# Two of the four layer norms in the attention phase (the inner norm that produces `h1`, and the norm before the expert block that produces `xn`) move from VectorE to ScalarE

A Trainium2 kernel in raw Bass, reviewed for correctness before it was run.

## The reference

~~~python
import numpy as np
import jax
import jax.numpy as jnp
def _softmax(x, axis=-1):
    return jax.nn.softmax(x, axis=axis)
def _gelu(x):
    return jax.nn.gelu(x, approximate=True)
def _silu(x):
    return jax.nn.silu(x)
def _sigmoid(x):
    return jax.nn.sigmoid(x)
def _layernorm(x, axis=-1, eps=1e-05):
    m = jnp.mean(x, axis=axis, keepdims=True)
    v = jnp.var(x, axis=axis, keepdims=True)
    return (x - m) / jnp.sqrt(v + eps)
def _scatter_add(tgt, idx, src, axis=0):
    return tgt.at[idx].add(src)
def _segment_sum(src, seg, n):
    return jax.ops.segment_sum(src, seg, n)
kernel_name = 'mk_sandwich_d1_jaxref_r4_c9ff54'
def setup_inputs(seed: int=0):
    np.random.seed(seed)
    _w = jnp.asarray
    def _L0_attn_setup():
        import jax, jax.numpy as jnp
        import numpy as np
        DIM = 256
        D_STATE = 16
        D_CONV = 4
        EXPAND = 2
        D_INNER = EXPAND * DIM
        BATCH = 4
        SEQ = 512
        def _reference_tuple_inner(x, in_proj_w, conv_w, x_proj_w, dt_proj_w, dt_proj_b, A_log, D, out_proj_w, norm_w, norm_b):
            Bsz, L, _ = x.shape
            shortcut = x
            mu = jnp.mean(x, axis=-1, keepdims=True)
            var = jnp.var(x, axis=-1, keepdims=True)
            h = (x - mu) / jnp.sqrt(var + 1e-05) * norm_w + norm_b
            h = h @ in_proj_w.T
            hp = jnp.pad(h, ((0, 0), (D_CONV - 1, 0), (0, 0)))
            h_conv = sum((hp[:, k:k + L, :] * conv_w[:, k] for k in range(D_CONV)))
            h = jax.nn.silu(h_conv)
            proj = h @ x_proj_w.T
            dt_in = proj[..., :1]
            B_param = proj[..., 1:1 + D_STATE]
            C_param = proj[..., 1 + D_STATE:]
            dt = jax.nn.softplus(dt_in @ dt_proj_w.T + dt_proj_b)
            A = -jnp.exp(A_log)
            def step(state, inp):
                dt_t, B_t, C_t, x_t = inp
                state = jnp.exp(A[None] * dt_t[:, :, None]) * state + B_t[:, None, :] * x_t[:, :, None]
                y = jnp.einsum('bnd,bd->bn', state, C_t) + D * x_t
                return (state, y)
            init = jnp.zeros((Bsz, D_INNER, D_STATE), x.dtype)
            xs = (jnp.swapaxes(dt, 0, 1), jnp.swapaxes(B_param, 0, 1), jnp.swapaxes(C_param, 0, 1), jnp.swapaxes(h, 0, 1))
            state, ys = jax.lax.scan(step, init, xs)
            y = jnp.swapaxes(ys, 0, 1)
            out = jax.nn.silu(y) @ out_proj_w.T + shortcut
            return (out, state)
        key = jax.random.key(seed)
        ks = jax.random.split(key, 9)
        n = lambda i, shape, scale=0.02: jax.random.normal(ks[i], shape, jnp.float32) * scale
        return {'x': jax.random.normal(ks[0], (BATCH, SEQ, DIM), jnp.float32), 'in_proj_w': n(1, (D_INNER, DIM)), 'conv_w': n(2, (D_INNER, D_CONV), 0.1), 'x_proj_w': n(3, (2 * D_STATE + 1, D_INNER)), 'dt_proj_w': n(4, (D_INNER, 1), 1.0), 'dt_proj_b': n(5, (D_INNER,), 0.1), 'A_log': jax.random.normal(ks[6], (D_INNER, D_STATE), jnp.float32), 'D': jnp.ones((D_INNER,), jnp.float32), 'out_proj_w': n(7, (DIM, D_INNER)), 'norm_w': jnp.ones((DIM,), jnp.float32), 'norm_b': jnp.zeros((DIM,), jnp.float32)}
    _L0_attn_in = _L0_attn_setup()
    def _L0_ffn_setup():
        import jax, jax.numpy as jnp
        import numpy as np
        H = 256
        I = 512
        E = 8
        B, S = (2, 256)
        def _swiglu(x, wg, wu, wd):
            return jax.nn.silu(x @ wg) * (x @ wu) @ wd
        key = jax.random.key(seed)
        ks = jax.random.split(key, 8)
        sc_h = 1.0 / np.sqrt(H)
        sc_i = 1.0 / np.sqrt(I)
        return {'hidden_states': jax.random.normal(ks[0], (B, S, H), jnp.float32), 'gate_w': jax.random.normal(ks[1], (H, E), jnp.float32) * sc_h, 'sh_gate': jax.random.normal(ks[2], (H, I), jnp.float32) * sc_h, 'sh_up': jax.random.normal(ks[3], (H, I), jnp.float32) * sc_h, 'sh_down': jax.random.normal(ks[4], (I, H), jnp.float32) * sc_i, 'rt_gate': jax.random.normal(ks[5], (E, H, I), jnp.float32) * sc_h, 'rt_up': jax.random.normal(ks[6], (E, H, I), jnp.float32) * sc_h, 'rt_down': jax.random.normal(ks[7], (E, I, H), jnp.float32) * sc_i}
    _L0_ffn_in = _L0_ffn_setup()
    _d = {'L0_attn_x': _L0_attn_in['x'], 'L0_attn_in_proj_w': _L0_attn_in['in_proj_w'], 'L0_attn_conv_w': _L0_attn_in['conv_w'], 'L0_attn_x_proj_w': _L0_attn_in['x_proj_w'], 'L0_attn_dt_proj_w': _L0_attn_in['dt_proj_w'], 'L0_attn_dt_proj_b': _L0_attn_in['dt_proj_b'], 'L0_attn_A_log': _L0_attn_in['A_log'], 'L0_attn_D': _L0_attn_in['D'], 'L0_attn_out_proj_w': _L0_attn_in['out_proj_w'], 'L0_attn_norm_w': _L0_attn_in['norm_w'], 'L0_attn_norm_b': _L0_attn_in['norm_b'], 'L0_ffn_gate_w': _L0_ffn_in['gate_w'], 'L0_ffn_sh_gate': _L0_ffn_in['sh_gate'], 'L0_ffn_sh_up': _L0_ffn_in['sh_up'], 'L0_ffn_sh_down': _L0_ffn_in['sh_down'], 'L0_ffn_rt_gate': _L0_ffn_in['rt_gate'], 'L0_ffn_rt_up': _L0_ffn_in['rt_up'], 'L0_ffn_rt_down': _L0_ffn_in['rt_down']}
    _x0 = _d['L0_attn_x']
    _d['L0_attn_x'] = jax.random.normal(jax.random.fold_in(jax.random.key(seed), 1), (8, 512, 256), dtype=_x0.dtype)
    del _x0
    return _d
def reference(L0_attn_x, L0_attn_in_proj_w, L0_attn_conv_w, L0_attn_x_proj_w, L0_attn_dt_proj_w, L0_attn_dt_proj_b, L0_attn_A_log, L0_attn_D, L0_attn_out_proj_w, L0_attn_norm_w, L0_attn_norm_b, L0_ffn_gate_w, L0_ffn_sh_gate, L0_ffn_sh_up, L0_ffn_sh_down, L0_ffn_rt_gate, L0_ffn_rt_up, L0_ffn_rt_down):
    def _L0_attn_ref(x, in_proj_w, conv_w, x_proj_w, dt_proj_w, dt_proj_b, A_log, D, out_proj_w, norm_w, norm_b):
        import jax, jax.numpy as jnp
        import numpy as np
        DIM = 256
        D_STATE = 16
        D_CONV = 4
        EXPAND = 2
        D_INNER = EXPAND * DIM
        BATCH = 4
        SEQ = 512
        def _reference_tuple_inner(x, in_proj_w, conv_w, x_proj_w, dt_proj_w, dt_proj_b, A_log, D, out_proj_w, norm_w, norm_b):
            Bsz, L, _ = x.shape
            shortcut = x
            mu = jnp.mean(x, axis=-1, keepdims=True)
            var = jnp.var(x, axis=-1, keepdims=True)
            h = (x - mu) / jnp.sqrt(var + 1e-05) * norm_w + norm_b
            h = h @ in_proj_w.T
            hp = jnp.pad(h, ((0, 0), (D_CONV - 1, 0), (0, 0)))
            h_conv = sum((hp[:, k:k + L, :] * conv_w[:, k] for k in range(D_CONV)))
            h = jax.nn.silu(h_conv)
            proj = h @ x_proj_w.T
            dt_in = proj[..., :1]
            B_param = proj[..., 1:1 + D_STATE]
            C_param = proj[..., 1 + D_STATE:]
            dt = jax.nn.softplus(dt_in @ dt_proj_w.T + dt_proj_b)
            A = -jnp.exp(A_log)
            def step(state, inp):
                dt_t, B_t, C_t, x_t = inp
                state = jnp.exp(A[None] * dt_t[:, :, None]) * state + B_t[:, None, :] * x_t[:, :, None]
                y = jnp.einsum('bnd,bd->bn', state, C_t) + D * x_t
                return (state, y)
            init = jnp.zeros((Bsz, D_INNER, D_STATE), x.dtype)
            xs = (jnp.swapaxes(dt, 0, 1), jnp.swapaxes(B_param, 0, 1), jnp.swapaxes(C_param, 0, 1), jnp.swapaxes(h, 0, 1))
            state, ys = jax.lax.scan(step, init, xs)
            y = jnp.swapaxes(ys, 0, 1)
            out = jax.nn.silu(y) @ out_proj_w.T + shortcut
            return (out, state)
        return _reference_tuple_inner(x, in_proj_w, conv_w, x_proj_w, dt_proj_w, dt_proj_b, A_log, D, out_proj_w, norm_w, norm_b)[0]
    def _L0_ffn_ref(hidden_states, gate_w, sh_gate, sh_up, sh_down, rt_gate, rt_up, rt_down):
        import jax, jax.numpy as jnp
        import numpy as np
        H = 256
        I = 512
        E = 8
        B, S = (2, 256)
        def _swiglu(x, wg, wu, wd):
            return jax.nn.silu(x @ wg) * (x @ wu) @ wd
        b, s, h = hidden_states.shape
        x = hidden_states.reshape(-1, h)
        logits = x @ gate_w
        top_val = jnp.max(logits, axis=-1, keepdims=True)
        top_id = jnp.argmax(logits, axis=-1)
        score = jax.nn.sigmoid(top_val)
        xs = x * score
        g = jnp.einsum('th,ehi->eti', xs, rt_gate)
        u = jnp.einsum('th,ehi->eti', xs, rt_up)
        act = jax.nn.silu(g) * u
        y = jnp.einsum('eti,eih->eth', act, rt_down)
        onehot = jax.nn.one_hot(top_id, E, dtype=x.dtype)
        routed = jnp.einsum('eth,te->th', y, onehot)
        shared = _swiglu(x, sh_gate, sh_up, sh_down)
        return (shared + routed).reshape(b, s, h)
    x = L0_attn_x
    x = x + _layernorm(_L0_attn_ref(_layernorm(x, axis=-1), L0_attn_in_proj_w, L0_attn_conv_w, L0_attn_x_proj_w, L0_attn_dt_proj_w, L0_attn_dt_proj_b, L0_attn_A_log, L0_attn_D, L0_attn_out_proj_w, L0_attn_norm_w, L0_attn_norm_b), axis=-1)
    x = x + _layernorm(_L0_ffn_ref(_layernorm(x, axis=-1), L0_ffn_gate_w, L0_ffn_sh_gate, L0_ffn_sh_up, L0_ffn_sh_down, L0_ffn_rt_gate, L0_ffn_rt_up, L0_ffn_rt_down), axis=-1)
    return x
_drawn_inputs = setup_inputs
def setup_inputs(seed=0):
    import zlib
    import numpy as np
    out = dict(_drawn_inputs(seed))
    spreads = {'L0_attn_D': (1.0, 0.6), 'L0_attn_norm_w': (1.0, 0.6), 'L0_attn_norm_b': (0.0, 0.8)}
    factors = {'L0_attn_in_proj_w': 5.254,
     'L0_attn_conv_w': 3.771,
     'L0_attn_x_proj_w': 8.0,
     'L0_attn_dt_proj_w': 8.0,
     'L0_attn_dt_proj_b': 8.0,
     'L0_attn_A_log': 8.0,
     'L0_attn_out_proj_w': 4.832}
    for name, (base, spread) in spreads.items():
        noise = np.random.default_rng([zlib.crc32(name.encode()), seed]).standard_normal(out[name].shape)
        drawn = base * np.exp(spread * noise) if base else spread * noise
        out[name] = jnp.asarray(drawn.astype(out[name].dtype))
    for name, factor in factors.items():
        out[name] = (out[name] * factor).astype(out[name].dtype)
    return out
~~~

## The kernel before

This version passed the check below.

Parts that the change does not touch are left out, as marked.

~~~python
from contextlib import ExitStack
import numpy as np
import concourse.bass as bass
from concourse import mybir
from concourse.alu_op_type import AluOpType as ALU
F32 = mybir.dt.float32
BF16 = mybir.dt.bfloat16
I32 = mybir.dt.int32
U32 = mybir.dt.uint32
ACT = mybir.ActivationFunctionType
AX = mybir.AxisListType
P = 128
EPS = 1e-5
HALF_ROOT = float(np.sqrt(0.5))
LN_MARGIN = 2e-9
def build(nc, x, winT, conv_w, xprojT, dt_w, dt_b, A_log, D, woutT, norm_w, norm_b,
          gate_w, sh_gate, sh_up, sh_down, rt_gate, rt_up, rt_down, out):
    NB, L, DIM = x.shape
    DIN = winT.shape[1]
    N = A_log.shape[1]
    TAPS = conv_w.shape[1]
    KC = DIM // P
    C = DIN // P
    J = L // P
    NT = NB * J
    TOK = NB * L
    E, _, FF = rt_gate.shape
    FC = FF // P
    SLOT_TILES = (TOK + E * (P - 1)) // P
    CL = C * L
    RING = 4
    FRING = 8
    G3 = 2 * N
    x1_d = nc.dram_tensor("x1_rows", (TOK, DIM), F32).ap()
    xn_d = nc.dram_tensor("xn_rows", (TOK, DIM), F32).ap()
    xnT_d = nc.dram_tensor("xn_columns", (NB, P, KC * L), F32).ap()
    xs_d = nc.dram_tensor("slot_in", (SLOT_TILES * P, DIM), F32).ap()
    y_d = nc.dram_tensor("slot_out", (SLOT_TILES * P, DIM), F32).ap()
    ctx = ExitStack()
    with ctx:
        def sb(name, shape, dt=F32, where=ctx):
            return where.enter_context(nc.sbuf_tensor(name, shape, dt))
        def sem(name):
            return ctx.enter_context(nc.semaphore(name))
        ps = [ctx.enter_context(nc.psum_tensor(f"bank{i}", [P, 512], F32)) for i in range(4, 8)]
        psY = ctx.enter_context(nc.psum_tensor("psY", [P, C, L], F32))
        psB, psC, psF, psG = ps
        ident = sb("ident", [P, P])
        logits = sb("logits", [P, NT, E])
        epsc = sb("epsc", [P, 1])
        mone = sb("mone", [P, 1])
        zrow = sb("zrow", [P, DIM])
        carrier = sb("carrier", [P, 1])
        A = ExitStack()
        ctx.enter_context(A)
        win = sb("win", [P, KC, DIN], where=A)
        cw = sb("cw", [P, C, TAPS], where=A)
        xp = sb("xp", [P, C, 1 + G3], where=A)
        w_dt = sb("w_dt", [P, C, P], where=A)
        w_bc = sb("w_bc", [P, C, 4, G3], where=A)
        dtw = sb("dtw", [P, C], where=A)
        dtb = sb("dtb", [P, C], where=A)
        alog = sb("alog", [P, C, N], where=A)
        aneg = sb("aneg", [P, C, N], where=A)
        dcol = sb("dcol", [P, C], where=A)
        wout = sb("wout", [P, C, DIM], where=A)
        nw = sb("nw", [P, KC], where=A)
        nb_ = sb("nb", [P, KC], where=A)
        gw = sb("gw", [P, KC, E], where=A)
        sel_f = sb("sel_f", [P, G3], where=A)
        sel = sb("sel", [P, G3], BF16, where=A)
        decay = [sb(f"decay{i}", [P, C, L], where=A) for i in range(RING)]
        st = [sb(f"state{i}", [P, C, L], where=A) for i in range(RING)]
        dt = [sb(f"dt{i}", [P, C, L], where=A) for i in range(2)]
        xh = [sb(f"xh{i}", [P, C, L], where=A) for i in range(2)]
        acc = sb("acc", [P, C, L], where=A)
        tmp = sb("tmp", [P, C, L], where=A)
        yv = sb("yv", [P, C, L], where=A)
        sq = sb("sq", [P, C, L], where=A)
        bbc = [sb(f"bbc{i}", [P, L], where=A) for i in range(RING)]
        parts = [sb(f"parts{i}", [P, L], BF16, where=A) for i in range(2)]
        rest = sb("rest", [P, L], where=A)
        xin = sb("xin", [P, J, DIM], where=A)
        xres = sb("xres", [P, J, DIM], where=A)
        h0 = [sb(f"h0_{i}", [P, J, DIM], where=A) for i in range(2)]
        h1 = sb("h1", [P, J, DIM], where=A)
        hT = sb("hT", [P, KC, L], where=A)
        ao = h1
        x1 = sb("x1", [P, J, DIM], where=A)
        xn = sb("xn", [P, J, DIM], where=A)
        xnTb = sb("xnTb", [P, KC, L], where=A)
        bst = [sb(f"bst{i}", [P, J, 6], where=A) for i in range(4)]
        mv = [sb(f"mv{i}", [P, J, 2], where=A) for i in range(4)]
        lnv = [sb(f"lnv{i}", [P, J], where=A) for i in range(4)]
        rstd = [sb(f"rstd{i}", [P, J], where=A) for i in range(4)]
        A.close()
        M = ctx.enter_context(ExitStack())
        WG = ExitStack()
        ctx.enter_context(WG)
        wg = sb("wg", [P, E, KC, FF], where=WG)
        WG.close()
        HALF = NT // 2
        fx1 = sb("fx1", [P, HALF, DIM], where=M)
        sb("wg_rest", [P, E * KC * FF - HALF * DIM], where=M)
        wu = sb("wu", [P, E, KC, FF], where=M)
        wd = sb("wd", [P, E, FC, DIM], where=M)
        SH = ExitStack()
        ctx.enter_context(SH)
        shg = sb("shg", [P, KC, FF], where=SH)
        shu = sb("shu", [P, KC, FF], where=SH)
        shd = sb("shd", [P, FC, DIM], where=SH)
        xg = [sb("xg0", [P, KC, L], where=SH)]
        SH.close()
        fx0 = sb("fx0", [P, HALF, DIM], where=M)
        ysh = sb("ysh", [P, NT, DIM], where=M)
        sg = [sb(f"sg{i}", [P, FF], where=M) for i in range(2)]
        xg.append(sb("xg1", [P, KC, L], where=M))
        xsl = [sb(f"xsl{i}", [P, DIM], where=M) for i in range(2)]
        xsT = [sb(f"xsT{i}", [P, KC, P], where=M) for i in range(2)]
        MS = ExitStack()
        ctx.enter_context(MS)
        actS = [sb(f"actS{i}", [P, FC, L], where=MS) for i in range(2)]
        MS.close()
        actN = [sb(f"actN{i}", [P, FF], where=M) for i in range(2)]
        actT = [sb(f"actT{i}", [P, FC, P], where=M) for i in range(2)]
        yo = [sb(f"yo{i}", [P, DIM], where=M) for i in range(2)]
        fy = [sb(f"fy{i}", [P, 2, DIM], where=M) for i in range(FRING)]
        R = ctx.enter_context(ExitStack())
        rt = {n: sb(n, [P, NT, E], where=R) for n in ("oh", "cnt", "incl", "q")}
        iotaE = sb("iotaE", [P, E], where=R)
        iotaEi = sb("iotaEi", [P, E], I32, where=R)
        iotaJ = sb("iotaJ", [1, SLOT_TILES], where=R)
        iotaJi = sb("iotaJi", [1, SLOT_TILES], I32, where=R)
        mx = sb("mx", [P, NT], where=R)
        mn = sb("mn", [P, NT], where=R)
        score = sb("score", [P, NT], where=R)
        slotf = sb("slotf", [P, NT], where=R)
        slot = sb("slot", [P, NT], I32, where=R)
# ... lines 139 to 172 left out
        sf = sem("scalar_chain")
        mv_ready = [sem(f"mv_ready{i}") for i in range(4)]
        rs_ready = [sem(f"rs_ready{i}") for i in range(4)]
        h0_ready = sem("h0_ready")
        h1_ready = sem("h1_ready")
        h1T_ready = sem("h1T_ready")
        hT_ready = sem("hT_ready")
        inproj_ready = sem("inproj_ready")
# ... lines 181 to 195 left out
        x1_ready = sem("x1_ready")
        xn_ready = sem("xn_ready")
        xnT_ready = sem("xnT_ready")
        xnT_copied = sem("xnT_copied")
# ... lines 200 to 242 left out
        NCONST = 11
# ... lines 244 to 250 left out
        def pick(v, i):
            return v[bass.ds(i, 1)].rearrange("a p c -> p (a c)") if len(v.shape) == 3 else \
                v[bass.ds(i, 1)].rearrange("a p j c -> p (a j) c")
        block = ctx.enter_context(nc.Block())
        @block.sync
        def _(sp):
            sp.dma_start(xin[:], xb_v[0]).then_inc(x_loaded, 16)
            for dst, src in (
                (win, winT.rearrange("(k p) n -> p k n", p=P)),
                (cw, conv_w.rearrange("(c p) k -> p c k", p=P)),
# ... lines 261 to 269 left out
            ):
                sp.dma_start(dst[:], src).then_inc(consts, 16)
            sp.wait_ge(zeroed, 1)
            sp.dma_start(xs_d.rearrange("(t p) c -> p t c", p=P),
                         zrow[:].unsqueeze(1).broadcast_to([P, SLOT_TILES, DIM])).then_inc(slots_zeroed, 16)
            def back_dma(b):
# ... lines 276 to 281 left out
                sp.wait_ge(x1_ready, b + 1)
                sp.dma_start(pick(x1b_v, b), x1[:]).then_inc(x1_stored, 16)
                sp.wait_ge(xn_ready, b + 1)
                sp.dma_start(pick(xnb_v, b), xn[:]).then_inc(xn_stored, 16)
                sp.wait_ge(xnT_copied, b + 1)
                sp.dma_start(xnT_d[bass.ds(b, 1)].rearrange("a p c -> p (a c)"),
# ... lines 288 to 302 left out
            sp.wait_ge(logit_kept, NB)
            for dst, src in ((shg, sh_gate), (shu, sh_up), (shd, sh_down)):
                sp.dma_start(dst[:], src.rearrange("(k p) n -> p k n", p=P)).then_inc(sh_loaded, 16)
            for g in (0, 1):
                sp.dma_start(xg[g][:].rearrange("p k t -> p (k t)"), xnT_d[g]).then_inc(xg_loaded[g], 16)
# ... lines 308 to 321 left out
            load_slots(1, 1)
            def load_residual(dst, h):
                for g in range(NB // 2):
                    rows = slice((h * NB // 2 + g) * J, (h * NB // 2 + g + 1) * J)
                    sp.dma_start(dst[:, g * J:(g + 1) * J, :], x1t_v[:, rows, :]).then_inc(f_loaded[h], 16)
            sp.wait_ge(s_down, 2 * NB)
            load_residual(fx0, 0)
# ... lines 329 to 337 left out
            load_residual(fx1, 1)
            def store_out(q, i, src, first):
                sp.wait_ge(f_ready, q + 1)
                sp.dma_start(outp_v[bass.ds(q, 1)].rearrange("a p h c -> p (a h) c"),
                             src[:, bass.ds(2 * (q - first), 2), :]).then_inc(f_stored[i], 16)
            NQ = NT // 2
            for h, src in enumerate((fx0, fx1)):
                with sp.Fori(h * NQ // 2, (h + 1) * NQ // 2 - 1, 2) as q:
                    for i in range(2):
                        store_out(q + i, i, src, h * NQ // 2)
            sp.wait_ge(f_stored[0], 16 * (NQ // 2))
            sp.wait_ge(f_stored[1], 16 * (NQ // 2))
# ... lines 350 to 390 left out
            nc.gpsimd.memset(onesT[:], 1.0)
            nc.gpsimd.memset(upper[:], 1.0).then_inc(iotas, 1)
            pool.wait_ge(iotas, 1)
            nc.gpsimd.affine_select(out=upper[:], in_=upper[:], compare_op=ALU.is_gt, fill=0.0, base=0,
                                    pattern=[[1, P]], channel_multiplier=-1).then_inc(iotas, 1)
            pool.wait_ge(score_ready, 1)
            pool.wait_ge(slot_ready, 1)
            pool.wait_ge(slots_zeroed, 16)
            for b in range(NB):
                pool.wait_ge(xrow_loaded[b % 2], 16 * (b // 2 + 1))
                nc.gpsimd.tensor_tensor(xrow[b % 2][:], xrow[b % 2][:],
                                        score[:, b * J:(b + 1) * J].unsqueeze(2).broadcast_to([P, J, DIM]),
                                        ALU.mult).then_inc(xrow_scaled, 1)
                pool.wait_ge(xrow_scaled, b + 1)
                for j in range(J):
                    t = b * J + j
                    nc.gpsimd.indirect_dma_start(
                        out=xs_d, out_offset=bass.IndirectOffsetOnAxis(slot[:, t:t + 1].bitcast(U32), 0),
                        in_=xrow[b % 2][:, j, :], in_offset=None).then_inc(scattered[b % 2], 16)
            pool.wait_ge(yo_stored[0], 16 * ((SLOT_TILES + 1) // 2))
            pool.wait_ge(yo_stored[1], 16 * (SLOT_TILES // 2))
            for t in range(NT):
                q = t // 2
                if t % 2 == 0 and q >= FRING:
                    pool.wait_ge(f_ready, q - FRING + 1)
                nc.gpsimd.indirect_dma_start(
                    out=fy[q % FRING][:, t % 2, :], out_offset=None, in_=y_d,
                    in_offset=bass.IndirectOffsetOnAxis(slot[:, t:t + 1].bitcast(U32), 0),
                ).then_inc(gathered[q % FRING], 16)
        @block.scalar
        def _(act):
            def ln_exp_tables():
                nc.scalar.preload_act_table_set("natural_log_exp_and_others")
            ln_exp_tables()
            act.wait_ge(consts, 16 * NCONST)
            nc.scalar.activation(alog[:], alog[:], ACT.Exp).then_inc(aexp, 1)
            act.wait_ge(setup, 1)
            def inv_std(i, b):
                act.wait_ge(mv_ready[i], b + 1)
                nc.scalar.activation(lnv[i][:], mv[i][:, :, 1], ACT.Ln, bias=epsc[:]).then_inc(rs_ready[i], 1)
                act.wait_ge(rs_ready[i], 2 * b + 1)
                nc.scalar.activation(rstd[i][:], lnv[i][:], ACT.Exp, scale=-0.5).then_inc(rs_ready[i], 1)
            def front(f, par, slot_):
                first = isinstance(f, int) and f == 0
                if slot_ == 2:
                    inv_std(0, f)
                if slot_ == 4:
                    inv_std(1, f)
                if slot_ == 5:
                    for k in range(KC):
                        act.wait_ge(h1T_ready, KC * f + k + 1)
                        if k == 0 and not first:
                            act.wait_ge(inproj_ready, C * f)
                        last = nc.scalar.activation(hT[:, k], (psF, psG)[k][:], ACT.Identity,
                                                    scale=nw[:, k:k + 1], bias=nb_[:, k:k + 1])
                    last.then_inc(hT_ready, 1)
                if slot_ in (6, 7):
                    for c in (0, 1) if slot_ == 6 else (2, 3):
                        act.wait_ge(inproj_ready, C * f + c + 1)
                        if c == 0 and not first:
                            act.wait_ge(dt_ready, f)
                        nc.scalar.activation(acc[:, c], (psF, psG)[c % 2][:], ACT.Identity,
                                             scale=cw[:, c, TAPS - 1:TAPS])
                        nc.scalar.activation(sq[:, c], (psF, psG)[c % 2][:], ACT.Identity).then_inc(tap_done, 1)
                if slot_ == 9:
                    act.wait_ge(conv_done, C * (f + 1))
                    if not (isinstance(f, int) and f < 2):
                        act.wait_ge(yv_done, f - 1)
                    nc.scalar.activation(xh[par][:], acc[:], ACT.Silu).then_inc(xh_ready, 1)
                    ln_exp_tables()
                if slot_ == 10:
                    act.wait_ge(dtin_ready, f + 1)
                    act.wait_ge(xh_ready, f + 1)
                    for c in range(C):
                        last = nc.scalar.activation(acc[:, c], psF[:], ACT.Identity,
                                                    scale=dtw[:, c:c + 1], bias=dtb[:, c:c + 1])
                    last.then_inc(z_done, 1)
                    act.wait_ge(z_done, f + 1)
                    nc.scalar.activation(tmp[:], acc[:], ACT.Abs).then_inc(sf, 1)
                    act.wait_ge(sf, 4 * f + 1)
                    nc.scalar.activation(tmp[:], tmp[:], ACT.Exp, scale=-1.0).then_inc(sf, 1)
                if slot_ == 11:
                    act.wait_ge(sf, 4 * f + 2)
                    nc.scalar.activation(sq[:], tmp[:], ACT.Square, scale=HALF_ROOT).then_inc(sq_ready, 1)
                    if not (isinstance(f, int) and f < 2):
                        act.wait_ge(oproj_ready, 2 * f - 2)
                    nc.scalar.activation(yv[:], tmp[:], ACT.Identity, bias=1.0).then_inc(sf, 1)
                if slot_ == 12:
                    act.wait_ge(sf, 4 * f + 3)
                    nc.scalar.activation(yv[:], yv[:], ACT.Identity, bias=mone[:]).then_inc(sf, 1)
                    act.wait_ge(sf, 4 * f + 4)
                    nc.scalar.activation(dt[par][:], yv[:], ACT.Ln, bias=1.0).then_inc(soft_ready, 1)
            def back(b, slot_):
                if slot_ == 1:
                    act.wait_ge(yv_done, b + 1)
                    nc.scalar.activation(yv[:], yv[:], ACT.Silu).then_inc(ys_ready, 1)
                    ln_exp_tables()
                if slot_ == 4:
                    inv_std(2, b)
                if slot_ == 5:
                    inv_std(3, b)
                if slot_ == 8:
                    for k in range(KC):
                        act.wait_ge(xnT_ready, KC * b + k + 1)
                        last = nc.scalar.activation(xnTb[:, k], (psF, psG)[k][:], ACT.Identity)
                    last.then_inc(xnT_copied, 1)
            def copy_b(n, r):
                act.wait_ge(b_bcast, n + 1)
                if not (isinstance(n, int) and n < RING):
                    act.wait_ge(bx_ready, n - RING + 1)
                nc.scalar.activation(bbc[r][:], psB[:], ACT.Identity).then_inc(b_copied, 1)
            def decays(n, par, d):
                if not (isinstance(n, int) and n < RING):
                    act.wait_ge(scanned, n - RING + 1)
                for c in range(C):
                    e = nc.scalar.activation(decay[d % RING][:, c, 1:L], dt[par][:, c, 1:L], ACT.Exp,
                                             scale=aneg[:, c, d:d + 1])
                e.then_inc(decay_ready, 1)
            def iteration(i, par, do_front, do_back, last):
                for d in range(N):
                    n = i * N + d
                    if d == N - 1 and not last:
                        act.wait_ge(dt_ready, i + 2)
                    if not (last and d == N - 1):
                        decays(n + 1, par if d < N - 1 else 1 - par, (d + 1) % N)
                    if not (last and d >= N - 2):
                        copy_b(n + 2, (d + 2) % RING)
                    if do_back:
                        back(i - 1, d)
                    if do_front:
                        front(i + 1, 1 - par, d)
            for s in range(N):
                front(0, 0, s)
            copy_b(0, 0)
            copy_b(1, 1)
            act.wait_ge(dt_ready, 1)
            decays(0, 0, 0)
            iteration(0, 0, True, False, False)
            with act.Fori(1, NB - 2, 2) as i:
                iteration(i, 1, True, True, False)
                iteration(i + 1, 0, True, True, False)
            iteration(NB - 1, 1, False, True, True)
            for s in range(N):
# ... lines 534 to 542 left out
            def sh_keep(g):
                for h in range(2):
                    act.wait_ge(s_down, 2 * g + h + 1)
                    nc.scalar.activation(ysh[:, bass.ds(g * J + 2 * h, 2), :].rearrange("p a c -> p (a c)"),
                                         (psF, psG)[h][:], ACT.Identity).then_inc(s_kept, 1)
            for c in range(FC):
                sh_silu(0, c)
# ... lines 550 to 574 left out
            def rt_out(s, i):
                act.wait_ge(r_down, s + 1)
                if not (isinstance(s, int) and s < 2):
                    act.wait_ge(yo_stored[i], (s - i) * 8)
                nc.scalar.activation(yo[i][:], (psF, psG)[i][:, 0:DIM], ACT.Identity).then_inc(yo_ready, 1)
                act.wait_ge(yo_ready, s + 1)
                act.dma_start(pick(yt_v, s), yo[i][:]).then_inc(yo_stored[i], 16)
# ... lines 582 to 597 left out
            def fin(q, i):
                act.wait_ge(f_mv, q + 1)
                nc.scalar.activation(fln[i][:], fmv[i][:, :, 1], ACT.Ln, bias=epsc[:])
                nc.scalar.activation(fnm[i][:], fmv[i][:, :, 0], ACT.Identity, scale=-1.0).then_inc(f_rs, 1)
                act.wait_ge(f_rs, 3 * q + 1)
                nc.scalar.activation(frs[i][:], fln[i][:], ACT.Exp, scale=-0.5).then_inc(f_rs, 1)
                act.wait_ge(f_rs, 3 * q + 2)
                for h in range(2):
                    last = nc.scalar.activation(fnm[i][:, h:h + 1], fnm[i][:, h:h + 1], ACT.Identity,
                                                scale=frs[i][:, h:h + 1])
                last.then_inc(f_rs, 1)
                act.wait_ge(f_rs, 3 * q + 3)
                for h in range(2):
                    last = nc.scalar.activation(fy[i][:, h, :], fy[i][:, h, :], ACT.Identity,
                                                scale=frs[i][:, h:h + 1], bias=fnm[i][:, h:h + 1])
                last.then_inc(f_normed, 1)
            with act.Fori(0, NT // 2 - FRING + 1, FRING) as q:
                for i in range(FRING):
                    fin(q + i, i)
        VF_PER = 10
        VB_PER = 3
        @block.vector
        def _(dve):
            nc.vector.memset(epsc[:], EPS)
            nc.vector.memset(mone[:], -1.0)
            for i in range(RING):
# ... lines 624 to 626 left out
            for g in range(4):
                nc.vector.tensor_copy(w_bc[:, :, g, :], xp[:, :, 1:1 + G3])
            dve.wait_ge(ident_made, 2)
            nc.vector.tensor_tensor(sel_f[:], ident[:, 0:G3], ident[:, 64:64 + G3], ALU.add).then_inc(vf, 1)
            dve.wait_ge(vf, 1)
            nc.vector.tensor_tensor(sel[:], sel_f[:], ident[:, 96:96 + G3], ALU.add)
            dve.wait_ge(aexp, 1)
            nc.vector.tensor_scalar(aneg[:], alog[:], -1.0, None, ALU.mult).then_inc(setup, 1)
            VF0 = 1
            class Chain:
                def __init__(self, s, per, base):
                    self.s, self.per, self.base, self.n = s, per, base, 0
                def link(self, b, ins):
                    self.n += 1
                    ins.then_inc(self.s, 1)
                    dve.wait_ge(self.s, b * self.per + self.base + (self.n - 1) % self.per + 1)
            cf = Chain(vf, VF_PER, VF0)
            cb = Chain(vb, VB_PER, 0)
            def stats(i, chain, b, src):
                for j in range(J):
                    last = nc.vector.bn_stats(out=bst[i][:, j, :], in_=src[:, j, :])
                chain.link(b, last)
                nc.vector.memset(carrier[:], 0.0)
                for j in range(J):
                    last = nc.vector.bn_aggr(out=mv[i][:, j, :], in_=bst[i][:, j, :])
                last.then_inc(mv_ready[i], 1)
            def normed(i, b, dst, src):
                dve.wait_ge(rs_ready[i], 2 * (b + 1))
                dve.wait_ge(mv_ready[i], b + 1)
                for j in range(J):
                    last = nc.vector.tensor_scalar(dst[:, j, :], src[:, j, :], mv[i][:, j, 0:1],
                                                   rstd[i][:, j:j + 1], ALU.subtract, ALU.mult)
                return last
            def front(f, par, slot_):
                first = isinstance(f, int) and f == 0
                if slot_ == 1:
                    dve.wait_ge(x_loaded, 16 * (f + 1))
                    stats(0, cf, f, xin)
                if slot_ == 3:
                    normed(0, f, h0[par], xin).then_inc(h0_ready, 1)
                    dve.wait_ge(h0_ready, f + 1)
                    stats(1, cf, f, h0[par])
                if slot_ == 4:
                    if not first:
                        dve.wait_ge(h1T_ready, KC * f)
                    normed(1, f, h1, h0[par]).then_inc(h1_ready, 1)
                if slot_ in (7, 8):
                    pair = (0, 1) if slot_ == 7 else (2, 3)
                    dve.wait_ge(tap_done, C * f + pair[1] + 1)
                    for s in range(1, TAPS):
                        for c in pair:
                            last = nc.vector.scalar_tensor_tensor(
                                out=acc[:, c, s:L], in0=sq[:, c, 0:L - s],
                                scalar=cw[:, c, TAPS - 1 - s:TAPS - s], in1=acc[:, c, s:L],
                                op0=ALU.mult, op1=ALU.add)
                            if s == TAPS - 1:
                                last.then_inc(conv_done, 1)
                        if s < TAPS - 1:
                            cf.link(f, last)
                if slot_ == 12:
                    dve.wait_ge(proj_ready, f + 1)
                    cf.link(f, nc.vector.tensor_copy(parts[par][:], psG[:]))
                    last = nc.vector.tensor_tensor(rest[64:P], psG[64:P, :], parts[par][64:P], ALU.subtract)
                    cf.link(f, last)
                    nc.vector.tensor_copy(parts[par][64:P], rest[64:P]).then_inc(parts_ready, 1)
                    dve.wait_ge(parts_ready, 2 * f + 1)
                    nc.vector.tensor_tensor(parts[par][96:P], rest[96:P], parts[par][96:P],
                                            ALU.subtract).then_inc(parts_ready, 1)
                if slot_ == 14:
                    dve.wait_ge(loss_ready, f + 1)
                    dve.wait_ge(sq_ready, f + 1)
                    cf.link(f, nc.vector.scalar_tensor_tensor(out=yv[:], in0=yv[:], scalar=LN_MARGIN, in1=sq[:],
                                                              op0=ALU.add, op1=ALU.min))
                    cf.link(f, nc.vector.tensor_tensor(tmp[:], tmp[:], yv[:], ALU.subtract))
                    nc.vector.scalar_tensor_tensor(out=dt[par][:], in0=acc[:], scalar=0.0, in1=tmp[:],
                                                   op0=ALU.max, op1=ALU.add).then_inc(dt_ready, 1)
            def back(b, par, slot_):
                if slot_ == 0:
                    dve.wait_ge(summed, N * (b + 1))
                    for c in range(C):
                        last = nc.vector.scalar_tensor_tensor(out=yv[:, c], in0=xh[par][:, c],
                                                              scalar=dcol[:, c:c + 1], in1=psY[:, c],
                                                              op0=ALU.mult, op1=ALU.add)
                    last.then_inc(yv_done, 1)
                if slot_ == 3:
                    for h in range(2):
                        dve.wait_ge(oproj_ready, 2 * b + h + 1)
                        last = nc.vector.tensor_tensor(ao[:, 2 * h:2 * h + 2].rearrange("p a c -> p (a c)"),
                                                       (psF, psG)[h][:],
                                                       h0[par][:, 2 * h:2 * h + 2].rearrange("p a c -> p (a c)"),
                                                       ALU.add)
                    last.then_inc(ao_done, 1)
                    dve.wait_ge(ao_done, b + 1)
                    stats(2, cb, b, ao)
                if slot_ == 4:
                    dve.wait_ge(xres_loaded, 16 * (b + 1))
                    cb.link(b, normed(2, b, x1, ao))
                    nc.vector.tensor_tensor(x1[:], x1[:], xres[:], ALU.add).then_inc(x1_ready, 1)
                    dve.wait_ge(x1_ready, b + 1)
                    stats(3, cb, b, x1)
                if slot_ == 5:
                    normed(3, b, xn, x1).then_inc(xn_ready, 1)
                if slot_ == 9:
                    dve.wait_ge(logit_ready, b + 1)
                    nc.vector.tensor_copy(logits[:, bass.ds(b * J, J), :].rearrange("p j e -> p (j e)"),
                                          psF[:, 0:J * E]).then_inc(logit_kept, 1)
            def beside(i, par, do_front, do_back, d):
                if do_back:
                    back(i - 1, 1 - par, d)
                if do_front:
                    front(i + 1, 1 - par, d)
            def iteration(i, par, do_front, do_back):
                for d in range(N):
                    n = i * N + d
                    dve.wait_ge(decay_ready, n + 1)
                    dve.wait_ge(bx_ready, n + 1)
                    w = st[d % RING]
                    nc.vector.tensor_tensor_scan(w[:].rearrange("p c t -> p (c t)"),
                                                 decay[d % RING][:].rearrange("p c t -> p (c t)"),
                                                 w[:].rearrange("p c t -> p (c t)"),
                                                 0.0, ALU.mult, ALU.add).then_inc(scanned, 1)
                    late = d in (0, 3)
                    if not late:
                        beside(i, par, do_front, do_back, d)
                    dve.wait_ge(c_bcast, n + 1)
                    dve.wait_ge(scanned, n + 1)
                    nc.vector.tensor_tensor(w[:], w[:],
                                            psC[:].unsqueeze(1).broadcast_to([P, C, L]),
                                            ALU.mult).then_inc(weighted, 1)
                    if late:
                        beside(i, par, do_front, do_back, d)
            for s in range(N):
                front(0, 0, s)
            iteration(0, 0, True, False)
            with dve.Fori(1, NB - 2, 2) as i:
                iteration(i, 1, True, True)
                iteration(i + 1, 0, True, True)
            iteration(NB - 1, 1, False, True)
            for s in range(N):
                back(NB - 1, 1, s)
            rn = [0]
            def link(ins):
                rn[0] += 1
                ins.then_inc(rc, 1)
                dve.wait_ge(rc, rn[0])
            def bt(a):
                return a.unsqueeze(2).broadcast_to([P, NT, E])
            def be(a):
                return a.unsqueeze(1).broadcast_to([P, NT, E])
            oh, cnt, incl, q = rt["oh"], rt["cnt"], rt["incl"], rt["q"]
            dve.wait_ge(iotas, 2)
# ... lines 778 to 836 left out
            S = SLOT_TILES
# ... lines 838 to 856 left out
            def fin_sum(q, i):
# ... lines 858 to 867 left out
                last.then_inc(f_mv, 1)
            def fin_out(q, i, dst, first):
                dve.wait_ge(f_normed, q + 1)
                pair = dst[:, bass.ds(2 * (q - first), 2), :]
                nc.vector.tensor_tensor(pair, fy[i][:], pair, ALU.add).then_inc(f_ready, 1)
            NQ = NT // 2
            LAG = 2
# ... lines 875 to 884 left out
        def _(pe):
            pe.wait_ge(ident_made, 2)
            pe.wait_ge(consts, 16 * NCONST)
            pe.wait_ge(setup, 1)
            def bcast_row(dst, par, r):
                return nc.tensor.matmul(dst[:], sel[:, r:r + 1].broadcast_to([P, P]), parts[par][:],
                                        start=True, stop=True)
            def front(f, par, slot_):
                first = isinstance(f, int) and f == 0
                if slot_ == 4:
                    pe.wait_ge(h1_ready, f + 1)
                    if not first:
                        pe.wait_ge(z_done, f)
                        pe.wait_ge(parts_ready, 2 * f)
                    if not (isinstance(f, int) and f < 2):
                        pe.wait_ge(ao_done, f - 1)
                    for k in range(KC):
                        for j in range(J):
                            last = nc.tensor.transpose((psF, psG)[k][:, j * P:(j + 1) * P],
                                                       h1[:, j, k * P:(k + 1) * P], ident[:])
                        last.then_inc(h1T_ready, 1)
                if slot_ in (5, 6):
                    pe.wait_ge(hT_ready, f + 1)
# ... lines 908 to 926 left out
            def back(b, slot_, fronts):
# ... lines 928 to 941 left out
                if slot_ == 7:
                    pe.wait_ge(xn_ready, b + 1)
                    if isinstance(fronts, int) and fronts == NB:
                        pe.wait_ge(ao_done, b + 1)
                    else:
                        pe.wait_ge(tap_done, C * (fronts + 1))
                    for k in range(KC):
                        for j in range(J):
                            last = nc.tensor.transpose((psF, psG)[k][:, j * P:(j + 1) * P],
                                                       xn[:, j, k * P:(k + 1) * P], ident[:])
                        last.then_inc(xnT_ready, 1)
                if slot_ == 8:
# ... lines 954 to 1063 left out
            S = SLOT_TILES
# ... lines 1065 to 1090 left out
def kernel(**inputs):
    import concourse.bacc as _bacc
    from concourse.bass_utils import run_bass_kernel_spmd as _run
    def given(name, transposed=False):
        a = np.asarray(inputs[name])
        return np.ascontiguousarray(a.T if transposed else a)
    def columns(name):
        return np.ascontiguousarray(np.asarray(inputs[name]).reshape(-1, P).T)
    data = {
        "x": given("L0_attn_x"),
# ... lines 1101 to 1119 left out
    args = [nc.dram_tensor(f"in_{n}", a.shape, mybir.dt.from_np(a.dtype), kind="ExternalInput").ap()
            for n, a in data.items()]
    res = nc.dram_tensor("result", data["x"].shape, F32, kind="ExternalOutput").ap()
    build(nc, *args, res)
    r = _run(nc, [{f"in_{n}": a for n, a in data.items()}], core_ids=[0])
    return r.results[0]["result"]
~~~

## The change

The version takes load off VectorE during the scan loop by having ScalarE apply norms 1 and 3. A new `normed` in the scalar block computes `rstd` from the variance, forms `-mean * rstd` in a small tile `nmr`, and writes `rstd * x - mean * rstd` with one Identity activation per 256-column row. VectorE still produces the statistics, and the consumers still wait on `h1_ready` and `xn_ready`. Norms 0 and 2 keep the old split, with ScalarE computing `rstd` and VectorE applying it.

~~~diff
--- before.py
+++ after.py
@@ -92,8 +92,9 @@
         bst = [sb(f"bst{i}", [P, J, 6], where=A) for i in range(4)]
         mv = [sb(f"mv{i}", [P, J, 2], where=A) for i in range(4)]
         lnv = [sb(f"lnv{i}", [P, J], where=A) for i in range(4)]
         rstd = [sb(f"rstd{i}", [P, J], where=A) for i in range(4)]
+        nmr = {i: sb(f"nmr{i}", [P, J], where=A) for i in (1, 3)}
         A.close()
         M = ctx.enter_context(ExitStack())
         WG = ExitStack()
         ctx.enter_context(WG)
@@ -429,14 +430,32 @@
                 act.wait_ge(mv_ready[i], b + 1)
                 nc.scalar.activation(lnv[i][:], mv[i][:, :, 1], ACT.Ln, bias=epsc[:]).then_inc(rs_ready[i], 1)
                 act.wait_ge(rs_ready[i], 2 * b + 1)
                 nc.scalar.activation(rstd[i][:], lnv[i][:], ACT.Exp, scale=-0.5).then_inc(rs_ready[i], 1)
+            def normed(i, b, dst, src):
+                act.wait_ge(mv_ready[i], b + 1)
+                nc.scalar.activation(lnv[i][:], mv[i][:, :, 1], ACT.Ln, bias=epsc[:])
+                nc.scalar.activation(nmr[i][:], mv[i][:, :, 0], ACT.Identity, scale=-1.0).then_inc(rs_ready[i], 1)
+                act.wait_ge(rs_ready[i], 3 * b + 1)
+                nc.scalar.activation(rstd[i][:], lnv[i][:], ACT.Exp, scale=-0.5).then_inc(rs_ready[i], 1)
+                act.wait_ge(rs_ready[i], 3 * b + 2)
+                for j in range(J):
+                    last = nc.scalar.activation(nmr[i][:, j:j + 1], nmr[i][:, j:j + 1], ACT.Identity,
+                                                scale=rstd[i][:, j:j + 1])
+                last.then_inc(rs_ready[i], 1)
+                act.wait_ge(rs_ready[i], 3 * b + 3)
+                for j in range(J):
+                    last = nc.scalar.activation(dst[:, j, :], src[:, j, :], ACT.Identity,
+                                                scale=rstd[i][:, j:j + 1], bias=nmr[i][:, j:j + 1])
+                return last
             def front(f, par, slot_):
                 first = isinstance(f, int) and f == 0
                 if slot_ == 2:
                     inv_std(0, f)
                 if slot_ == 4:
-                    inv_std(1, f)
+                    if not first:
+                        act.wait_ge(h1T_ready, KC * f)
+                    normed(1, f, h1, h0[par]).then_inc(h1_ready, 1)
                 if slot_ == 5:
                     for k in range(KC):
                         act.wait_ge(h1T_ready, KC * f + k + 1)
                         if k == 0 and not first:
@@ -487,9 +506,9 @@
                     ln_exp_tables()
                 if slot_ == 4:
                     inv_std(2, b)
                 if slot_ == 5:
-                    inv_std(3, b)
+                    normed(3, b, xn, x1).then_inc(xn_ready, 1)
                 if slot_ == 8:
                     for k in range(KC):
                         act.wait_ge(xnT_ready, KC * b + k + 1)
                         last = nc.scalar.activation(xnTb[:, k], (psF, psG)[k][:], ACT.Identity)
@@ -665,12 +684,8 @@
                 if slot_ == 3:
                     normed(0, f, h0[par], xin).then_inc(h0_ready, 1)
                     dve.wait_ge(h0_ready, f + 1)
                     stats(1, cf, f, h0[par])
-                if slot_ == 4:
-                    if not first:
-                        dve.wait_ge(h1T_ready, KC * f)
-                    normed(1, f, h1, h0[par]).then_inc(h1_ready, 1)
                 if slot_ in (7, 8):
                     pair = (0, 1) if slot_ == 7 else (2, 3)
                     dve.wait_ge(tap_done, C * f + pair[1] + 1)
                     for s in range(1, TAPS):
@@ -723,10 +738,8 @@
                     cb.link(b, normed(2, b, x1, ao))
                     nc.vector.tensor_tensor(x1[:], x1[:], xres[:], ALU.add).then_inc(x1_ready, 1)
                     dve.wait_ge(x1_ready, b + 1)
                     stats(3, cb, b, x1)
-                if slot_ == 5:
-                    normed(3, b, xn, x1).then_inc(xn_ready, 1)
                 if slot_ == 9:
                     dve.wait_ge(logit_ready, b + 1)
                     nc.vector.tensor_copy(logits[:, bass.ds(b * J, J), :].rearrange("p j e -> p (j e)"),
                                           psF[:, 0:J * E]).then_inc(logit_kept, 1)
~~~

## The check

The check is the build for the chip, then a run in the instruction-level simulator with its race detector on. The run must end, and the outputs must be finite and agree with the reference within bounds. The ways it can end:

A. it passes
B. a data race: two accesses to the same memory (SBUF, PSUM or DRAM) that nothing orders, a PSUM bank conflict among them
C. a semaphore race: a wait that different increments can meet, or an increment or clear that is not ordered with a wait and can change what the wait sees
D. deadlock or hang: instructions wait on each other for ever, whether the build finds the cycle, the simulator stops, or the run times out
E. NaN or inf turns up in an output or on the way
F. wrong values: finite, but they differ from the reference by more than the check allows
G. a read of memory that was never written or still holds another tile's data, or an access out of bounds
H. the build refuses the kernel: no space, an operand or instruction that the hardware rules do not allow, or a check of the builder such as low-precision accumulation
I. the chip stops the program with an error

## The review, before the run

**Semaphore counts.** `rs_ready[1]` and `rs_ready[3]` now rise three times per trip, and the waits are `3 * b + 1`, `+ 2` and `+ 3`. Only ScalarE increments or reads them now, because the two VectorE `normed` calls that waited for `2 * (b + 1)` are gone. `rs_ready[0]` and `rs_ready[2]` stay at two per trip. `h1_ready` and `xn_ready` still rise once per trip. The removed calls were not chain links, so `VF_PER = 10` (2 stats + 4 conv + 2 + 2) and `VB_PER = 3` still hold.

**Deadlock.** At slot 4 ScalarE runs `inv_std(2, b)` before the front's `normed(1, ...)`, so VectorE's slot 4 receives `rs_ready[2]`. `mv_ready[1]` comes from VectorE's slot 3 and `mv_ready[3]` from its slot 4. The old code had the same waits, and no new cycle appears.

**`mv`, `lnv`, `nmr`.** ScalarE waits for its own increments between dependent steps. VectorE's next write of `mv[1]` or `mv[3]` comes an iteration later, after `decay_ready` waits on later ScalarE work. The pattern matches `fin`, which already passed.

**`xn` and `x1`.** ScalarE already waited for the previous `xnT_ready` in slot 8, so the old transposes are finished. VectorE's next `x1` write waits for a later `rs_ready[2]`. Protection against the earlier stores appears to come through `xres_loaded`, which precedes `mv_ready[3]`; the loads are in omitted lines.

**`h0[par]`.** ScalarE reads it after `mv_ready[1]`. It is rewritten two trips later, behind later ScalarE signals.

**Space.** Phase A is about 197 KB per partition, and two 16-byte tiles still fit under roughly 208 KiB.

**Numerics.** `rstd*x - mean*rstd` in fp32 is adequate for normalised data. Identity is already used between Ln and Exp.

**`h1`: least trust.** The allocation section says `ao = h1`, so this buffer has two lives. In iteration `i`, `back(i-1)` uses it as `ao` and `front(i+1)` then uses it as `h1`. VectorE's order is:
- Slot 3: write `ao`, run `stats(2, cb, b, ao)`, then the front's `stats(1, cf, f, h0[par])`, which raises `mv_ready[1]`.
- Slot 4: a scan over 2048 columns, then `cb.link(b, normed(2, b, x1, ao))`, which reads `ao`.
- Slot 4, before the change: the front's write of `h1`, behind that read on the same engine and behind the link's wait.

The write is now on ScalarE. Its waits are `act.wait_ge(h1T_ready, KC * f)` and `act.wait_ge(mv_ready[i], b + 1)`, then its own `rs_ready[1]`. For `i = 1`, `b = 0` and `f = 2`:
- `h1T_ready >= 4` covers the transposes of front 1, a trip earlier.
- `mv_ready[1] >= 3` fires in VectorE's slot 3, before the slot-4 read of `ao`.
- `decays(n + 1)` waits for `scanned >= n - 2`, and `copy_b(n + 2)` for `bx_ready >= n - 1`. Both are older than that read.
- `inv_std(2, b)` only enables the reader; ScalarE never waits for `vb` or `x1_ready` before writing `h1`.

So the ScalarE write of `h1[:, j, :]` and the VectorE read of `ao[:, j, :]` are unordered. The overlap is also plausible in time. After `mv_ready[1]`, VectorE still owes a scan of over 2 µs, while ScalarE needs only about eight short activations before it writes. VectorE could then normalise the next batch's `h1` in place of `ao`. Every trip with both a front and a back is exposed, `i = 1` to `NB - 2`. `iteration(0)` has no back and the last has no front, so both are clean. A wait on `x1_ready >= b + 1` before the ScalarE write, or a separate `ao` tile, would close it.

The race detector should stop the run at the first such pair, before any values are compared.

Chances: A 4%, B 89%, C 2%, D 1%, E 0.5%, F 2%, G 0.5%, H 0.5%, I 0.5%.
Forecast: B

## The result

The version failed with a data race.

~~~text
RaceCondition: Single-core race (core 0)
WRITE(h1) without proper synchronization with prior op READ(h1) which is DVE instruction #175, but this WRITE is only synchronized with DVE instructions through #173.
Prior Instruction I-2669 : DVE TensorScalarPtr wait:S[mv_ready2]>=R[DVE_DVE___fori_2546_i_snap_2549] out=[dt.float32@x1_set:[[1024, 128], [1, 256]]] in=[dt.float32@h1_set:[[1024, 128], [1, 256]], dt.float32@mv2_set:[[8, 128], [1, 1]], dt.float32@rstd2_set:[[4, 128], [1, 1]]] op0=AluOpType.subtract reverse0=False op1=AluOpType.mult reverse1=False apply_transpose=False is_tensor_scalar_addr=False is_scalar_tensor_tensor=False is_tensor_tensor_scan=False negate_second_output=False 
Current Instruction I-1209 : ACT Activation wait:S[rs_ready1]>=R[Activation_tmp_1206] out=[dt.float32@h1_set:[[1024, 128], [1, 256]]] in=[dt.float32@h0_0_set:[[1024, 128], [1, 256]], dt.float32@nmr1_set:[[4, 128], [1, 1]], dt.float32@rstd1_set:[[4, 128], [1, 1]], 0] func=ActivationFunctionType.Identity 
~~~

## The repair

A later version passed the same check. Against the failing version:

~~~diff
--- before.py
+++ after.py
@@ -79,19 +79,19 @@
         sq = sb("sq", [P, C, L], where=A)
         bbc = [sb(f"bbc{i}", [P, L], where=A) for i in range(RING)]
         parts = [sb(f"parts{i}", [P, L], BF16, where=A) for i in range(2)]
         rest = sb("rest", [P, L], where=A)
         xin = sb("xin", [P, J, DIM], where=A)
         xres = sb("xres", [P, J, DIM], where=A)
         h0 = [sb(f"h0_{i}", [P, J, DIM], where=A) for i in range(2)]
         h1 = sb("h1", [P, J, DIM], where=A)
         hT = sb("hT", [P, KC, L], where=A)
-        ao = h1
+        ao = sb("ao", [P, J, DIM], where=A)
         x1 = sb("x1", [P, J, DIM], where=A)
         xn = sb("xn", [P, J, DIM], where=A)
         xnTb = sb("xnTb", [P, KC, L], where=A)
         bst = [sb(f"bst{i}", [P, J, 6], where=A) for i in range(4)]
         mv = [sb(f"mv{i}", [P, J, 2], where=A) for i in range(4)]
         lnv = [sb(f"lnv{i}", [P, J], where=A) for i in range(4)]
         rstd = [sb(f"rstd{i}", [P, J], where=A) for i in range(4)]
         nmr = {i: sb(f"nmr{i}", [P, J], where=A) for i in (1, 3)}
         A.close()
~~~

## Why

The fault is one buffer with two lives, `ao = h1`, together with a write that moved to another engine.

In a trip that has both a back and a front, VectorE uses the buffer as `ao` for the back batch. At slot 3 it writes `ao` and runs `stats(2, cb, b, ao)`. At slot 4 it reads `ao` again in `cb.link(b, normed(2, b, x1, ao))`. Only afterwards may the front batch fill the same bytes as `h1`.

Before the change that fill stood on VectorE behind the read. The wait in `cb.link`, and later the wait on `x1_ready`, came between the two. The change put the fill into the scalar block:

- `act.wait_ge(h1T_ready, KC * f)` covers PE's transposes of the previous front's `h1`.
- `act.wait_ge(mv_ready[i], b + 1)` with `i = 1` covers VectorE through the last `bn_aggr` of `stats(1, cf, f, h0[par])`, in slot 3.
- The waits on `rs_ready[1]` are met by ScalarE's own increments.
- `inv_std(2, b)`, earlier in slot 4, waits for `mv_ready[2]`, which is older still. Its result enables VectorE's read but reports nothing about that read ending.

No wait covers VectorE's slot-4 read of `ao`.

The message names this pair. The prior operation reads `h1` with `mv2` and `rstd2` and writes `x1`, so it is `normed(2, ...)`. Its wait is on `mv_ready2`, so it is the `j = 0` instruction. The current operation writes `h1` from `h0_0`, `nmr1` and `rstd1` after a wait on `rs_ready1`, so it is the `j = 0` row of ScalarE's `normed(1, ...)`.

`h0_0` with a register-valued wait places the write in `iteration(i, 1, True, True, False)`, whose front runs with parity 0. For the read, the threshold `b + 1` equals `i` in that half of the loop body, which fits the snapped loop register.

The numbers fit too. From the last `bn_aggr` of slot 3, VectorE issues one scan for `d = 4` and then the `j = 0` read. If only engine instructions are counted, these are #173, #174 and #175, and the write is "only synchronized with DVE instructions through #173". The counting rule itself is not shown.

The repair is one line: `ao = sb("ao", [P, J, DIM], where=A)`. It cures the fault, because the two lives no longer share bytes:

- `ao` is written by VectorE, and the readers visible in the printed code are on VectorE too, ordered by `ao_done` and the chain.
- `h1` is written by ScalarE and read by PE, ordered by `h1_ready` one way and `h1T_ready` the other.

The price is 4 × 256 × 4 = 4096 bytes per partition. No line of the repair is unrelated. The move of norm 3 and the new `rs_ready` counts stayed as they were and passed the same check.

A wait on `x1_ready >= f - 1` before ScalarE writes `h1`, for fronts that run beside a back, would also order the pair without new space. It would hold ScalarE behind VectorE. Not run.

The evidence does not settle whether values would have come out wrong in this schedule, since the run stopped at the race.

## On a chip

Yes, harm is possible: the page "Trainium Architecture — The Big Picture" in the Trainium skill says the engines run in parallel and that unsynchronised access to the same memory is a real hazard. If ScalarE's write came first, VectorE would compute `x1` from rows of the next front's `h1` instead of `ao`, finite but wrong. How often the timing would allow that is not run.

## The review in hindsight

The review was right, on the pair of instructions as well as on the letter. The deciding step was to treat `ao = h1` as two lives and ask what the moved write had inherited from VectorE's program order. It then listed the ScalarE waits of slot 4, the `b_bcast` wait in `copy_b` apart, and placed them against the slot-4 read: "`mv_ready[1] >= 3` fires in VectorE's slot 3, before the slot-4 read of `ao`." The tool's #173 and #175 fit that gap.

It also offered the repair that was later made, "a separate `ao` tile". Its space figure of about 197 KB leaves room for the extra 4 KiB.

Its "about eight short activations" before the write is close. The code has seven in `normed`: Ln, Identity, Exp and four Identity. Nothing rests on that count.

## What to carry to other kernels

When an operation moves from one engine to another, it loses the ordering that program order on the old engine gave it, except where a semaphore also carries it. List all earlier readers and writers of its output, aliases such as `ao = h1` included, and find for each a semaphore, raised once that access has finished, that the new engine waits on, directly or through the waits of other engines. Check in the same way the later writers of its inputs and the later users of its output. A wait on the operation's inputs does not cover a later read of the old contents of its output. If no wait covers that read, add one, or give each life its own tile where space allows and check the waits of each life.
